# A change to a kernel

A Trainium2 kernel in raw Bass. Each change is traced through the code before it is run; then its result is given, and at the end why.

## The inputs

From the reference program:

~~~python
kernel_name = 'mk_conv_seq_d4_conv_nhwc384_r4_cfc780'
~~~

The reference program's inputs, by name, type and shape:

~~~text
x: float32 [16, 56, 56, 96]
L0_conv_mask_matrix: float32 [1024, 1, 49, 49]
L0_conv_norm1_scale: float32 [96]
L0_conv_norm1_bias: float32 [96]
L0_conv_qkv_w: float32 [96, 288]
L0_conv_qkv_b: float32 [288]
L0_conv_rel_bias_table: float32 [169, 12]
L0_conv_proj_w: float32 [96, 96]
L0_conv_proj_b: float32 [96]
L0_conv_norm2_scale: float32 [96]
L0_conv_norm2_bias: float32 [96]
L0_conv_mlp_w1: float32 [96, 384]
L0_conv_mlp_b1: float32 [384]
L0_conv_mlp_w2: float32 [384, 96]
L0_conv_mlp_b2: float32 [96]
L1_conv_norm1_w: float32 [96]
L1_conv_norm1_b: float32 [96]
L1_conv_qkv_w: float32 [96, 288]
L1_conv_qkv_b: float32 [288]
L1_conv_rel_bias_table: float32 [169, 12]
L1_conv_proj_w: float32 [96, 96]
L1_conv_proj_b: float32 [96]
L1_conv_norm2_w: float32 [96]
L1_conv_norm2_b: float32 [96]
L1_conv_mlp_w1: float32 [96, 384]
L1_conv_mlp_b1: float32 [384]
L1_conv_mlp_w2: float32 [384, 96]
L1_conv_mlp_b2: float32 [96]
L2_conv_norm1_w: float32 [96]
L2_conv_norm1_b: float32 [96]
L2_conv_qkv_w: float32 [288, 96]
L2_conv_qkv_b: float32 [288]
L2_conv_rel_bias_table: float32 [169, 12]
L2_conv_proj_w: float32 [96, 96]
L2_conv_proj_b: float32 [96]
L2_conv_norm2_w: float32 [96]
L2_conv_norm2_b: float32 [96]
L2_conv_fc1_w: float32 [384, 96]
L2_conv_fc1_b: float32 [384]
L2_conv_fc2_w: float32 [96, 384]
L2_conv_fc2_b: float32 [96]
L3_conv_ln1_g: float32 [96]
L3_conv_ln1_b: float32 [96]
L3_conv_qkv_w: float32 [96, 288]
L3_conv_qkv_b: float32 [288]
L3_conv_proj_w: float32 [96, 96]
L3_conv_proj_b: float32 [96]
L3_conv_rpb_table: float32 [169, 4]
L3_conv_ln2_g: float32 [96]
L3_conv_ln2_b: float32 [96]
L3_conv_fc1_w: float32 [96, 384]
L3_conv_fc1_b: float32 [384]
L3_conv_ln3_g: float32 [384]
L3_conv_ln3_b: float32 [384]
L3_conv_fc2_w: float32 [384, 96]
L3_conv_fc2_b: float32 [96]
~~~

## The kernel

This version passes the check below. Parts that the changes do not touch are left out, as marked.

~~~python
import numpy as np
import concourse.bass as bass
from concourse import mybir
from contextlib import ExitStack
F32 = mybir.dt.float32
ALU = mybir.AluOpType
ACT = mybir.ActivationFunctionType
AX = mybir.AxisListType
B, H, W, C = 16, 56, 56, 96
WS, SHIFT = 7, 3
N = WS * WS
NWR = H // WS
PAIRS_IMG = NWR * NWR // 2
ROW2 = 64
TOK = ROW2 + WS * WS
PAIR = 2 * N
IMGS = 4
GROUPS = B // IMGS
NP = IMGS * PAIRS_IMG
QUAD = 4
NQ = NP // QUAD
HID = 4 * C
HC = HID // 128
LAYERS = 4
EPS = 1e-5
HEADS = [12, 12, 12, 4]
KEYROW = 4 * N
TABLE = 2 * WS - 1
HALF = 54
SQUARES = 4 * QUAD * PAIR
SHIFTS = (3 * 12 + 4) * N
FIRST = 3 * PAIRS_IMG
GRP = 32
P = 128
def names(l):
    if l == 0:
        k = ["norm1_scale", "norm1_bias", "qkv_w", "qkv_b", "rel_bias_table", "proj_w", "proj_b",
             "norm2_scale", "norm2_bias", "mlp_w1", "mlp_b1", "mlp_w2", "mlp_b2"]
    elif l == 1:
        k = ["norm1_w", "norm1_b", "qkv_w", "qkv_b", "rel_bias_table", "proj_w", "proj_b",
             "norm2_w", "norm2_b", "mlp_w1", "mlp_b1", "mlp_w2", "mlp_b2"]
    elif l == 2:
        k = ["norm1_w", "norm1_b", "qkv_w", "qkv_b", "rel_bias_table", "proj_w", "proj_b",
             "norm2_w", "norm2_b", "fc1_w", "fc1_b", "fc2_w", "fc2_b"]
    else:
        k = ["ln1_g", "ln1_b", "qkv_w", "qkv_b", "rpb_table", "proj_w", "proj_b",
             "ln2_g", "ln2_b", "fc1_w", "fc1_b", "fc2_w", "fc2_b"]
    roles = ["g1", "b1", "wqkv", "bqkv", "table", "wp", "bp", "g2", "b2", "w1", "c1", "w2", "c2"]
    return {r: f"L{l}_conv_{n}" for r, n in zip(roles, k)}
class Unit:
    def __init__(self, index, count, offset=0, pairs=0, pair_count=None):
        self.base, self.count, self.offset = index, count, offset
        self.pairs, self.pair_count = pairs, pair_count
        self.static = isinstance(index, int)
    def __add__(self, d):
        return Unit(self.base, self.count, self.offset + d, self.pairs, self.pair_count)
    def __sub__(self, d):
        return self + -d
    def pair(self, d):
        return Unit(self.pairs, self.pair_count, self.offset * QUAD + d)
    @property
    def index(self):
        return self.base + self.offset
    @property
    def done(self):
        return self.count + self.offset + 1
# ... lines 67 to 77 left out
    mask = np.where(win[:, None] != win[:, :, None], -100.0, 0.0).astype(np.float32)
# ... lines 79 to 81 left out
        m[ROW2:ROW2 + N, v] = mask[2 * (v // 2) + v % 2]
    c["mask4"] = m.reshape(P, 4 * N)
    return c
def build(nc, d, x_in, out):
    ctx = ExitStack()
    with ctx:
        def sb(name, shape):
            return ctx.enter_context(nc.sbuf_tensor(name, shape, F32))
        def sem(name):
            return ctx.enter_context(nc.semaphore(name))
        x = sb("x", [PAIR, 2 * NP, C])
        mask0 = sb("mask0", [TOK, 2, QUAD, N])
# ... lines 94 to 97 left out
        neghalf = sb("neghalf", [PAIR, QUAD])
# ... lines 99 to 106 left out
        ident = sb("ident", [P, P])
        kmask = sb("kmask", [C, 4])
        average = sb("average", [PAIR, PAIR])
        wqkv = sb("wqkv", [C + 1, LAYERS * 3 * C + 2 * (P - C)])
        wp = sb("wp", [C + 1, LAYERS, C])
        w1 = sb("w1", [C + 1, LAYERS, HID])
        w2 = sb("w2", [P, LAYERS, HC, C])
        c2 = sb("c2", [P, LAYERS, C])
        gb = sb("gb", [C, LAYERS, 4])
        gb3 = sb("gb3", [P, 2, HC])
        w3 = sb("w3", [P, HC, C + 1])
        bias = [sb(f"bias{l}", [P, 1 if l == 0 else 4, HEADS[l] * N]) for l in range(LAYERS)]
        xn = sb("xn", [PAIR, QUAD, C])
        hT = sb("hT", [C + 1, QUAD, 2, N])
        QT = sb("QT", [P, 2, QUAD, PAIR])
        room = sb("room", [P, 2 * QUAD * 2 * KEYROW])
        S = sb("S", [TOK, 2, 12 * N])
        mx = sb("mx", [TOK, 2, 12])
        PT = sb("PT", [PAIR, 4, 6, 2, N])
        Vd = sb("Vd", [PAIR, QUAD, 2, HALF])
        Vbd = sb("Vbd", [PAIR, 2, QUAD, 2, 2, HALF])
        rec = sb("rec", [TOK, QUAD * 12])
        Ot = sb("Ot", [TOK, QUAD, C])
        OT = sb("OT", [C + 1, QUAD, PAIR])
        xn4 = sb("xn4", [PAIR, 2, QUAD, C])
        h4 = sb("h4", [C + 1, 2, QUAD, PAIR])
        G = sb("G", [P, 2, HC, QUAD * PAIR])
# ... lines 134 to 146 left out
        mask4 = G[:, 0, 0, 0:4 * N].rearrange("p (a b) -> p a b", a=4)
        ps = ctx.enter_context(nc.psum_tensor("ps", [P, 8, 512], F32))
        s_const = sem("const_loaded")
        s_braw = sem("bias_raw_loaded")
        s_braw0 = sem("first_bias_raw_loaded")
        s_bsec = sem("bias_raw_copied")
        s_tab = sem("bias_tables_ready")
        s_memset = sem("pads_set")
        s_x = sem("x_loaded")
        s_x0 = sem("first_images_loaded")
        s_const2 = sem("third_layer_loaded")
        s_next = sem("next_group_loaded")
        s_out = sem("x_stored")
        s_fin = sem("group_finished")
# ... lines 161 to 167 left out
        s_mask = [sem("mask_even_loaded"), sem("mask_odd_loaded")]
# ... lines 169 to 196 left out
        PT_BANK = [3, 3, 3, 4]
        O_BANK, Z_BANK, X_BANK = 5, 6, 7
# ... lines 199 to 201 left out
        LAYER_WAITS = LAYERS * NP
        LAYER_QUADS = LAYERS * NQ
        RSTD_PHASES = 2 * LAYERS - 2
        def quad_steps(eng, base, body, full=4, first=0, last=NQ):
            skew, unroll = 2, 2
            pbase = base * QUAD if isinstance(base, int) else eng.snap(base * QUAD)
            for i in range(first - skew, first + full):
                body(Unit(0, base, i, 0, pbase), i, lambda d: first <= i + d < last)
            with eng.Fori(first + full, last - skew - unroll + 1, unroll) as r:
                n = eng.snap(base + r)
                r4 = eng.snap(r * QUAD)
                n4 = eng.snap(pbase + r4)
                nc.disable_value_cache = False
                for j in range(unroll):
                    body(Unit(r, n, j, r4, n4), j, lambda d: True)
                nc.disable_value_cache = True
            for i in range(last - skew, last + skew + 1):
                body(Unit(0, base, i, 0, pbase), i, lambda d: first <= i + d < last)
        def held_steps(eng, base):
            pbase = base * QUAD if isinstance(base, int) else eng.snap(base * QUAD)
            def step(body, i, **more):
                body(Unit(0, base, i, 0, pbase), i, lambda d: 0 <= i + d < NQ, **more)
            return step
        def rolled_steps(eng, base, body, last=NQ - 2):
            first, unroll = 4, 2
            pbase = eng.snap(base * QUAD)
            with eng.Fori(first, last - unroll + 1, unroll) as r:
                n = eng.snap(base + r)
                r4 = eng.snap(r * QUAD)
                n4 = eng.snap(pbase + r4)
                nc.disable_value_cache = False
                for j in range(unroll):
                    body(Unit(r, n, j, r4, n4), j, lambda d: True)
                nc.disable_value_cache = True
        def mlp_into_attention(of_mlp, mlp, of_att, attend):
            of_mlp(mlp, NQ - 2)
            of_att(attend, -2)
            of_mlp(mlp, NQ - 1)
            of_att(attend, -1, slots=(0, 1))
            of_mlp(mlp, NQ)
            of_att(attend, -1, slots=(2, 3))
            of_mlp(mlp, NQ + 1)
        def attention_into_mlp(of_att, attend, of_mlp, mlp):
            of_att(attend, NQ - 2)
            of_att(attend, NQ - 1)
            of_mlp(mlp, -2)
            of_att(attend, NQ, slots=(0, 1, 2))
            of_mlp(mlp, -1)
            of_att(attend, NQ, slots=(3,))
            of_mlp(mlp, 0)
            of_att(attend, NQ + 1)
            of_att(attend, NQ + 2)
            for i in range(1, 4):
                of_mlp(mlp, i)
        def fill(eng, layer):
            base, attend, _, enter, norm, _ = layer(0, 0)
            enter()
            norm()
            for i in (-2, -1):
                held_steps(eng, base)(attend, i)
# ... lines 262 to 283 left out
        def images_of(part):
            return (slice(0, IMGS - 1), slice(IMGS - 1, IMGS), slice(0, IMGS))[part]
        def norm_index(g, k, part):
            return g * 4 + 2 * k + part % 2
        def norm_bank(k, part):
            return X_BANK if k == 1 and part == 0 else O_BANK
        def early(l, i):
            return i.static and i.index < 0
        def turned_at(l, i):
            bank = (4 if i.index == -1 else 0) if early(l, i) else X_BANK
            return ps[0:C, bank, 0:QUAD * PAIR]
        def keys_at(l, i):
            return ps[0:P, 1 if early(l, i) else X_BANK, 0:QUAD * PAIR]
        def queries_at(l, i):
            return ps[0:P, 0 if early(l, i) else Z_BANK, 0:QUAD * PAIR]
        def qkv_at(l, j):
            wide = C if HEADS[l] == 12 else P
            return l * 3 * C + j * wide
        def values_of(t, nh, b):
            width = C // nh + 1
            return t[:, :, b * width:(b + 1) * width]
        def outputs_of(nh):
            width = 2 * (C // nh) + 2
            return ps[0:TOK, O_BANK, 0:QUAD * width * nh // 2].rearrange("p (j b n) -> p j b n", j=QUAD, n=width)
        def stand(eng):
            eng.sem_inc(s_stand, 1)
        def waits(eng):
            def wait(s, p):
                if not (p.static and p.index < 0):
                    eng.wait_ge(s, p.done)
            return wait
        def runs(first, last):
            A = NWR
            for r in range(WS):
                if r + SHIFT < WS:
                    rows = [(slice(first * A, last * A), first * H + r + SHIFT)]
                else:
                    rows = [(slice(m * A, m * A + A - 1), m * H + r + SHIFT) for m in range(first, last)]
                    rows.append((slice(first * A + A - 1, last * A, A), first * H + r + SHIFT - WS))
                for a, row in rows:
                    for w in range(2):
                        for j in range(4):
                            cut = WS if w == 0 else WS - SHIFT
                            q = N * w + WS * r
                            col = WS * (2 * j + w) + SHIFT
                            yield slice(q, q + cut), a, j, row, col
                            if w:
                                yield slice(q + cut, q + WS), a, j, row, (col + cut) % W
        def tokens(eng, g, store, s, first=0, last=IMGS, turn=0, turns=1):
            dram = out if store else x_in
            rows_of = x[:, bass.ds((g % 2) * NP, NP), :].rearrange("p (a j) c -> p a j c", j=4)
            for n, (q, a, j, row, col) in enumerate(runs(first, last)):
                if n % turns != turn:
                    continue
                step = a.step or 1
                count = len(range(a.start, a.stop, step))
                far = bass.AP(dram.tensor, g * (IMGS * H * W * C) + (row * W + col) * C,
                              [[C, q.stop - q.start], [step * WS * W * C, count], [1, C]])
                near = rows_of[q, a, j, :]
                dst, src = (far, near) if store else (near, far)
                eng.dma_start(dst, src).then_inc(s, 16)
        def mask_quad(sp, g, q, slot):
            for w in range(2):
                src = bass.AP(d["L0_conv_mask_matrix"].tensor,
                              (g * NP + q * QUAD) * (2 * N * N) + w * N * N,
                              [[N, N], [2 * N * N, QUAD], [1, N]])
                sp.dma_start(mask0[ROW2 * w:ROW2 * w + N, slot, :, :], src).then_inc(s_mask[slot], 16)
        TOK_DMAS = len(list(runs(0, IMGS)))
        HALF_DMAS = len(list(runs(0, IMGS // 2)))
        n_const, n_const2 = [0], [0]
        def load(eng, dst, src):
            eng.dma_start(dst, src).then_inc(s_const, 16)
            n_const[0] += 16
        def load_weights(eng, l, load):
            k = names(l)
            def row(name):
                return d[k[name]].rearrange("(a n) -> a n", a=1)
            def col(name):
                return d[k[name]].rearrange("(n a) -> n a", a=1)
            dh = C // HEADS[l]
            for rows, src in ((slice(0, C), d[k["wqkv"]]), (slice(C, C + 1), row("bqkv"))):
                for j in range(2):
                    dst, part = wqkv[rows, qkv_at(l, j):qkv_at(l, j + 1)], src[:, C * j:C * (j + 1)]
                    if HEADS[l] == 4:
                        dst = dst.rearrange("c (h n) -> c h n", n=GRP)[:, :, 0:dh]
                        part = part.rearrange("c (h n) -> c h n", n=dh)
                    load(eng, dst, part)
                for a in range(2):
                    at = qkv_at(l, 2) + a * (C // 2)
                    load(eng, wqkv[rows, at:at + C // 2].rearrange("c (t n) -> c t n", n=dh),
                         src[:, 2 * C:3 * C].rearrange("c (t a n) -> c t a n", a=2, n=dh)[:, :, a, :])
            load(eng, wp[0:C, l, :], d[k["wp"]])
            load(eng, wp[C:C + 1, l, :], row("bp"))
            load(eng, w1[0:C, l, :], d[k["w1"]])
            load(eng, w1[C:C + 1, l, :], row("c1"))
            load(eng, w2[:, l, :, :], d[k["w2"]].rearrange("(c p) n -> p c n", p=P))
            load(eng, c2[:, l, :], row("c2").to_broadcast([P, C]))
            for j, n in enumerate(("g1", "b1", "g2", "b2")):
                load(eng, gb[:, l, j:j + 1], col(n))
        def stage(l):
            return room[:, 12 * N * l:12 * N * l + HEADS[l] * N]
        def load_bias(eng, l, loaded):
            nh = HEADS[l]
            for r in range(WS):
                staged = stage(l)[WS * r:WS * (r + 1), :].rearrange("p (h a b) -> p h a b", h=nh, a=WS)
                for rk in range(WS):
                    src = bass.AP(d[names(l)["table"]].tensor, (r + rk) * TABLE,
                                  [[1, WS], [TABLE * TABLE, nh], [1, WS]])
                    eng.dma_start(staged[:, :, rk, :], src).then_inc(loaded, 16)
        @block.sync
        def _(sp):
            nc.disable_value_cache = True
            tokens(sp, 0, False, s_x0, 0, IMGS // 2, turn=0, turns=2)
            tokens(sp, 0, False, s_x, IMGS // 2, IMGS, turn=0, turns=2)
            load(sp, ident[:, :], d["ident"])
            load(sp, kmask[:, :], d["kmask"])
            load(sp, average[:, :], d["average"])
            sp.wait_ge(s_memset, 1)
            for l in (0, 3):
                load_weights(sp, l, load)
            for j, n in enumerate(("L3_conv_ln3_g", "L3_conv_ln3_b")):
                for c in range(HC):
                    load(sp, gb3[:, j, c:c + 1], d[n][P * c:P * (c + 1)].rearrange("(n a) -> n a", a=1))
            load(sp, mask4[:, :, :].rearrange("p a b -> p (a b)"), d["mask4"])
            for q in range(2):
                mask_quad(sp, 0, q, q)
            for g in range(GROUPS):
                for l in range(LAYERS):
# ... lines 412 to 439 left out
                    if l == 1 and g + 1 < GROUPS:
                        if g > 0:
                            sp.wait_ge(s_out, g * (16 * TOK_DMAS))
                        tokens(sp, g + 1, False, s_x)
                    if l == 2:
                        if g + 1 < GROUPS:
                            sp.wait_ge(s_x, (g + 1) * (16 * TOK_DMAS) + 16 * HALF_DMAS)
                        sp.sem_inc(s_next, 1)
            sp.wait_ge(m_res, GROUPS * LAYER_QUADS - NQ // 2)
            stand(sp)
            tokens(sp, GROUPS - 1, True, s_out, 0, IMGS // 2)
            sp.wait_ge(s_fin, GROUPS)
            tokens(sp, GROUPS - 1, True, s_out, IMGS // 2, IMGS, turn=0, turns=2)
            sp.wait_ge(s_out, (GROUPS - 1) * (16 * TOK_DMAS) + 2 * 16 * HALF_DMAS)
            stand(sp)
        @block.gpsimd
        def _(pool):
            for t in (mask0, room, Vbd):
                pool.memset(t[:], 0.0)
            for t in (hT, OT, h4):
                pool.memset(t[:], 1.0)
            for l in range(LAYERS):
                pool.memset(bias[l][:], 0.0)
            pool.memset(wqkv[:, qkv_at(LAYERS - 1, 0):qkv_at(LAYERS - 1, 2)].rearrange("p (h n) -> p h n", n=GRP)[:, :, C // 4:GRP], 0.0)
            pool.memset(eps[:], EPS)
            pool.memset(negone[:], -1.0)
            pool.memset(neghalf[:], -0.5).then_inc(s_memset, 1)
            pool.wait_ge(s_memset, 1)
            for l in range(1, LAYERS):
                load_bias(pool, l, s_braw)
            def pool_load(eng, dst, src):
                eng.dma_start(dst, src).then_inc(s_const2, 16)
                n_const2[0] += 16
            load_weights(pool, 2, pool_load)
            pool.wait_ge(s_braw, 16 * (LAYERS - 1) * WS * WS)
            pool.wait_ge(s_braw0, 16 * WS * WS)
            for l in range(LAYERS):
                pool.dma_start(stage(l)[ROW2:ROW2 + N, :], stage(l)[0:N, :]).then_inc(s_bsec, 16)
            def layer(l, g):
                xb = 0 if isinstance(g, int) else pool.snap((g % 2) * NP, min_val=0, max_val=NP)
                base = 0 if isinstance(g, int) else pool.snap(g * LAYER_QUADS + l * NQ)
                def image_rstd(group, k, part):
                    of = images_of(part)
                    pool.wait_ge(s_nm, norm_index(group, k, part) + 1)
                    pool.tensor_tensor(irstd[:, of], ivar[:, of], neghalf[:, of], ALU.pow).then_inc(s_pow, 1)
                def norm():
                    image_rstd(0, 0, 2)
                    pool.wait_ge(s_pow, 1)
                    pool.sem_inc(s_pow, 1)
                def mean_count(first):
                    count = g * NQ + first.index // QUAD + 1
                    return count if first.static else pool.snap(count)
                def token_rstd(first, phase):
                    count = (g * RSTD_PHASES + phase) * NQ
                    count = count + first.index // QUAD if first.static else pool.snap(count + first.index // QUAD)
                    four = bass.ds(first.index, QUAD)
                    pool.tensor_tensor(rstd[:, four], mv[:, four, 1], eps[:, :], ALU.add).then_inc(s_ve, 1)
                    pool.wait_ge(s_ve, count + 1)
                    stand(pool)
                    pool.tensor_tensor(rstd[:, four], rstd[:, four], neghalf[:, :], ALU.pow).then_inc(s_rstd, 1)
                    if l == LAYERS - 1:
                        minus = mean_count(first)
                        pool.tensor_tensor(nmr[:, four], mv[:, four, 0], negone[:, :], ALU.mult).then_inc(l_neg, 1)
                        pool.wait_ge(s_rstd, count + 1)
                        pool.wait_ge(l_neg, minus)
                        stand(pool)
# ... lines 506 to 508 left out
                def masked(quad, j, s):
                    if s == 0:
                        loaded = (g * NQ + quad.index - j % 2 + 2) * 16
                        pool.wait_ge(s_mask[j % 2], loaded if quad.static else pool.snap(loaded))
                    masks_of = mask0[:, j % 2, s, :].unsqueeze(1).to_broadcast([TOK, 12, N])
                    pool.tensor_tensor(masked_bias[:, s % 2, :, :],
                                       bias[0][0:TOK, 0, :].rearrange("p (h k) -> p h k", k=N), masks_of,
                                       ALU.add).then_inc(a_mb, 1)
# ... lines 517 to 555 left out
                def enter():
                    if l == 0:
                        pool.sem_inc(a_xc, NQ)
                mwait = waits(pool)
                def mlp(i, j0, on):
# ... lines 561 to 565 left out
                    if on(1):
# ... lines 567 to 569 left out
                        b = c2[0:PAIR, l, :].unsqueeze(1).to_broadcast([PAIR, QUAD, C])
                        pool.tensor_tensor(v, v, b, ALU.add).then_inc(m_c2, 1)
                    if l < LAYERS - 1 and on(-2):
                        mwait(m_mv, i - 2)
                        token_rstd(Unit((i - 2).index * QUAD, None), 2 * l)
                    if l == LAYERS - 1 and on(0):
                        pool.wait_ge(l_sq, g * NQ + i.index + 1)
                        mwait(m_w2, i - 2)
                        pool.tensor_tensor(Gs[:, s, :], G2[:, 0, :], G2[:, 1, :], ALU.add).then_inc(l_half, 1)
                        pool.wait_ge(l_half, g * NQ + i.index + 1)
                        pool.tensor_tensor(Gs[:, s, :], Gs[:, s, :], G2[:, 2, :], ALU.add).then_inc(l_sum, 1)
                    if l == LAYERS - 1 and on(-1):
                        o = (s + 1) % 2
# ... lines 583 to 593 left out
        def _(act):
            tokens(act, 0, False, s_x0, 0, IMGS // 2, turn=1, turns=2)
            tokens(act, 0, False, s_x, IMGS // 2, IMGS, turn=1, turns=2)
            act.wait_ge(s_memset, 1)
            load_bias(act, 0, s_braw0)
            load_weights(act, 1, load)
            act.wait_ge(s_const, n_const[0])
            act.wait_ge(s_const2, n_const2[0])
            def layer(l, g):
                xb = 0 if isinstance(g, int) else act.snap((g % 2) * NP, min_val=0, max_val=NP)
                base = 0 if isinstance(g, int) else act.snap(g * LAYER_QUADS + l * NQ)
# ... lines 605 to 607 left out
                def attend(i, j, on, slots=range(QUAD)):
                    o = (j + 1) % 2
                    def key_slot(a):
                        return act.activation(
                            Kbd[:, o, :, :, a, :].rearrange("p j w n -> p (j w) n"),
                            keys_at(l, i)[0:C, :].rearrange("p (g n) -> p g n", n=N), ACT.Copy, scale=kmask[:, a:a + 1])
                    for s in slots:
                        if l == 0 and s == 0 and on(2):
# ... lines 616 to 622 left out
                            act.activation(xn[:, :, :], x[:, bass.ds(xb + ahead.index * QUAD, QUAD), :],
                                           ACT.Identity, bias=nmr[:, at], scale=vpe[:, at]).then_inc(a_xn, 1)
                        e = (s + 1) % 2
                        prior = i.pair(s - 1)
# ... lines 627 to 666 left out
                def mlp(i, j0, on):
                    s = j0 % 2
                    if on(1):
# ... lines 670 to 672 left out
                        act.activation(h4[0:C, t, :, :].rearrange("p a b -> p (a b)"),
                                       ps[0:C, t, 0:QUAD * PAIR], ACT.Identity,
                                       bias=gb[:, l, 3:4], scale=gb[:, l, 2:3]).then_inc(m_h, 1)
                    if l == LAYERS - 1 and i.static and i.index == -2:
                        act.wait_ge(l_nmr, lbase + NQ // 2)
# ... lines 678 to 690 left out
                    if on(0):
                        mwait(m_w1, i)
                        mwait(m_w2, i - 2)
                        func = ACT.Gelu_apprx_tanh if l == 0 else ACT.Gelu
                        act.activation(G[:, s, :, :], ps[:, 2:2 + HC, 0:QUAD * PAIR], func).then_inc(m_g, 1)
                        if l == LAYERS - 1:
                            mwait(m_g, i)
# ... lines 698 to 702 left out
            with act.Fori(0, GROUPS) as g:
                all_layers(act, layer, g)
            act.wait_ge(s_fin, GROUPS)
            tokens(act, GROUPS - 1, True, s_out, IMGS // 2, IMGS, turn=1, turns=2)
        @block.tensor
        def _(pe):
            pe.wait_ge(s_const, n_const[0])
            pe.wait_ge(s_const2, n_const2[0])
            pe.wait_ge(s_memset, 1)
            pe.wait_ge(s_w3, 1)
            for c in range(HC):
                pe.matmul(ps[:, 0, 0:C], share3, w3[:, c, 0:C], start=(c == 0), stop=(c == HC - 1))
# ... lines 715 to 719 left out
            def layer(l, g):
# ... lines 721 to 725 left out
                def busy(bank, times, wide=512):
                    for _ in range(times):
                        pe.matmul(ps[:, bank, 512 - wide:512], ident[:, :], w2[:, :, :, :].rearrange("p l c n -> p (l c n)")[:, 0:wide], start=True, stop=True)
                def average_of(group, k, part, n):
                    of = images_of(part)
                    pe.wait_ge(s_avg, norm_index(group, k, part) * 4 + 2 * n + 1)
                    pe.matmul(ps[0:PAIR, norm_bank(k, part), of], average[:, :], isum[:, of],
                              start=True, stop=True).then_inc(s_avg, 1)
                def norm():
                    for n in range(2):
                        busy(2, 4)
                        average_of(0, 0, 2, n)
                def attend(i, j, on, slots=range(QUAD)):
                    t, o = j % 2, (j + 1) % 2
                    def project(dst, which):
                        at = slice(qkv_at(l, which), qkv_at(l, which + 1))
                        return pe.matmul(dst[0:at.stop - at.start, :], wqkv[:, at],
                                         hT[:, :, :, :].rearrange("p j w n -> p (j w n)"), start=True, stop=True)
# ... lines 744 to 861 left out
                def first(p, t, bank):
                    mwait(m_xn, p)
                    for j in range(QUAD):
                        last = pe.transpose(ps[0:C, bank, PAIR * j:PAIR * (j + 1)], xn4[:, t, j, :], ident[0:PAIR, 0:PAIR])
                    last.then_inc(m_t, 1)
# ... lines 867 to 894 left out
        def _(dve):
            def stats(u, half, at, n, t, bn):
                stand(dve)
                for j in range(n):
                    last = dve.bn_stats(bst[:, t, j, :], x[:, half + (at + j), :])
                last.then_inc(bn, 1)
            def aggregate(u, n, t, bn, ag):
                dve.wait_ge(bn, u.done)
                stand(dve)
                for j in range(n):
                    last = dve.bn_aggr(agg[:, t, j, :], bst[:, t, j, :])
                last.then_inc(ag, 1)
            def keep(u, at, n, t, ag, kept):
                dve.wait_ge(ag, u.done)
                dve.tensor_copy(mv[:, bass.ds(at, n), :], agg[:, t, 0:n, :]).then_inc(kept, 1)
            def all_stats(u, half, at, n, t, bn, ag, kept):
                stats(u, half, at, n, t, bn)
                aggregate(u, n, t, bn, ag)
                keep(u, at, n, t, ag, kept)
            def load_stats(i, j, on):
                if on(0):
                    stats(i, 0, i.index * QUAD, QUAD, j % 2, x_bn)
                if on(-1):
                    aggregate(i - 1, QUAD, (j + 1) % 2, x_bn, x_agg)
                    keep(i - 1, (i - 1).index * QUAD, QUAD, (j + 1) % 2, x_agg, x_mv)
            dve.wait_ge(s_x0, 16 * HALF_DMAS)
            quad_steps(dve, 0, load_stats, 2, 0, NQ // 2)
            dve.wait_ge(s_x, 16 * HALF_DMAS)
            quad_steps(dve, 0, load_stats, 2, NQ // 2, NQ)
            dve.wait_ge(s_memset, 1)
            dve.wait_ge(s_const, n_const[0])
            dve.wait_ge(s_const2, n_const2[0])
            dve.memset(share3, 1.0 / HID)
            dve.memset(w3[:, :, C], 1.0 / HID)
            for c in range(HC):
# ... lines 930 to 934 left out
            dve.tensor_tensor(w3[:, :, 0:C], w3[:, :, 0:C], ps[:, 0, 0:C].unsqueeze(1).to_broadcast([P, HC, C]),
                              ALU.subtract)
            dve.tensor_tensor(c2[:, LAYERS - 1, :], c2[:, LAYERS - 1, :], ps[:, 1, 0:C], ALU.add).then_inc(s_w3, 1)
            dve.wait_ge(s_braw, 16 * (LAYERS - 1) * WS * WS)
            dve.wait_ge(s_braw0, 16 * WS * WS)
            dve.wait_ge(s_bsec, 16 * LAYERS)
            for l in range(LAYERS):
                nh = HEADS[l]
                for v in range(1 if l == 0 else 4):
                    for w in range(2):
                        r = slice(ROW2 * w, ROW2 * w + N)
                        dst = bias[l][r, v, :].rearrange("p (h k) -> p h k", k=N)
                        src = stage(l)[r, :].rearrange("p (h k) -> p h k", k=N)[:, :, ::-1]
                        if l == 0:
                            last = dve.tensor_copy(dst, src)
                        else:
                            last = dve.tensor_tensor(dst, src, mask4[r, v, :].unsqueeze(1).to_broadcast([N, nh, N]),
                                                     ALU.add)
                last.then_inc(s_tab, 1)
            dve.wait_ge(s_tab, LAYERS)
            def layer(l, g):
                known_group = isinstance(g, int)
                xb = 0 if known_group else dve.snap((g % 2) * NP, min_val=0, max_val=NP)
# ... lines 958 to 965 left out
                def image_views(part):
                    of = images_of(part)
                    means = mv[:, :, 0].rearrange("p (i a) -> p i a", i=IMGS)[:, of, :]
                    dev = vpe[:, :].rearrange("p (i a) -> p i a", i=IMGS)[:, of, :]
                    pairs = slice(of.start * PAIRS_IMG, of.stop * PAIRS_IMG)
                    imb = imean[:, of].unsqueeze(2).to_broadcast([PAIR, of.stop - of.start, PAIRS_IMG])
                    return of, means, dev, pairs, imb
                def image_sums(group, k, part):
                    of, means, _, _, _ = image_views(part)
                    done = FIRST // QUAD if part == 0 else NQ
                    if k:
                        dve.wait_ge(a_mv, base + done)
                    else:
                        dve.wait_ge(x_mv, group * NQ + done)
                    stand(dve)
                    dve.reduce_sum(isum[:, of], means, axis=AX.X).then_inc(s_avg, 1)
                def image_squares(group, k, part):
                    of, means, dev, pairs, imb = image_views(part)
                    at, ch = norm_index(group, k, part) * 4, norm_index(group, k, part) * 6
                    dve.wait_ge(s_avg, at + 2)
                    stand(dve)
                    dve.tensor_copy(imean[:, of], ps[0:PAIR, norm_bank(k, part), of]).then_inc(s_chain, 1)
# ... lines 988 to 999 left out
                def image_var(group, k, part):
                    of, means, _, _, imb = image_views(part)
                    dve.wait_ge(s_avg, norm_index(group, k, part) * 4 + 4)
                    stand(dve)
                    dve.tensor_scalar(ivar[:, of], ps[0:PAIR, norm_bank(k, part), of], EPS, None,
                                      ALU.add).then_inc(s_nm, 1)
                    dve.tensor_copy(means, imb).then_inc(s_chain, 1)
                def image_scale(group, k, part):
                    of, _, dev, pairs, _ = image_views(part)
                    dve.wait_ge(s_pow, norm_index(group, k, part) + 1)
                    stand(dve)
                    dve.tensor_copy(dev, irstd[:, of].unsqueeze(2).to_broadcast(
                        [PAIR, of.stop - of.start, PAIRS_IMG])).then_inc(s_chain, 1)
                    dve.wait_ge(s_chain, norm_index(group, k, part) * 6 + 6)
                    stand(dve)
                    if k == 0:
                        dve.scalar_tensor_tensor(nmr[:, pairs], mv[:, pairs, 0], -1.0, vpe[:, pairs], ALU.mult,
                                                 ALU.mult).then_inc(s_nmr, 1)
                    stand(dve)
                def norm():
                    image_sums(0, 0, 2)
                    image_squares(0, 0, 2)
                    image_var(0, 0, 2)
                    image_scale(0, 0, 2)
                    dve.wait_ge(s_nmr, 1)
                    for s, n in ((s_avg, 4), (s_chain, 6), (s_nm, 1), (s_nmr, 1)):
                        dve.sem_inc(s, n)
                scale = vpe if l == 0 else rstd
                def normed(dst, p):
                    return dve.tensor_scalar(dst, x[:, xb + p, :], mv[:, p, 0:1], scale[:, bass.ds(p, 1)],
                                             ALU.subtract, ALU.mult)
                Ops = outputs_of(nh)
                def enter():
                    if l not in (0, 3):
                        return
                    dve.memset(Vd[:, :, :, 0:blocks * (dh + 1)].rearrange("p j a (t n) -> p (j a) t n", n=dh + 1)[:, :, :, dh],
                               1.0).then_inc(s_vones, 1)
                def clear():
                    dve.memset(ps[:, O_BANK, :], 1.0).then_inc(s_ones, 1)
                    dve.wait_ge(s_ones, g * LAYERS + l + 1)
                    stand(dve)
# ... lines 1041 to 1105 left out
                def mlp(i, j0, on):
# ... lines 1107 to 1166 left out
                    if not last_layer and on(-1):
# ... lines 1168 to 1171 left out
                        dve.tensor_tensor(v, ps[0:PAIR, 6 + o, 0:QUAD * C].rearrange("p (a c) -> p a c", c=C), v,
                                          ALU.add).then_inc(m_res, 1)
                        mwait(m_res, p)
                        all_stats(p, xb, p.index * QUAD, QUAD, 2 + o, m_bn, m_agg, m_mv)
# ... lines 1176 to 1195 left out
_CONST = constants()
def kernel(**inputs):
# ... lines 1198 to 1201 left out
    def give(name, a):
        a = np.ascontiguousarray(a)
        arrays[name + "_dram"] = a
        d[name] = nc.dram_tensor(name + "_dram", a.shape, mybir.dt.from_np(a.dtype), kind="ExternalInput").ap()
    for name, a in inputs.items():
        a = np.asarray(a)
        if name.endswith("_table"):
            a = a.T
        if name in ("L2_conv_qkv_w", "L2_conv_proj_w", "L2_conv_fc1_w", "L2_conv_fc2_w"):
            a = a.T
        give(name, a)
    for name, a in _CONST.items():
        give("k_" + name, a)
        d[name] = d.pop("k_" + name)
    out = nc.dram_tensor("out_0_dram", (B, H, W, C), F32, kind="ExternalOutput").ap()
    build(nc, d, d["x"], out)
    r = _run(nc, [arrays], core_ids=[0])
    return r.results[0]["out_0_dram"]
~~~

## The check

Each version is built for the chip and then run in the instruction-level simulator with its race detector on. The run must end, and the outputs must be finite and agree with the reference within bounds. A version can fail by a data race, a semaphore race, a deadlock, NaN or inf, wrong values, a read of memory that it has not written, or a refusal by the build. The simulator fills memory that was never written with NaN and refuses most reads of bytes that still belong to an earlier tile.

## Change 1, to the kernel above

~~~diff
--- before.py
+++ after.py
@@ -82,6 +82,51 @@
         m[ROW2:ROW2 + N, v] = mask[2 * (v // 2) + v % 2]
     c["mask4"] = m.reshape(P, 4 * N)
     return c
+def index_of_bias():
+    at = np.stack(np.meshgrid(np.arange(WS), np.arange(WS), indexing="ij")).reshape(2, -1)
+    rel = at[:, :, None] - at[:, None, :] + WS - 1
+    return rel[0] * TABLE + rel[1]
+def to_windows(x):
+    x = np.roll(x, (-SHIFT, -SHIFT), axis=(1, 2)).reshape(GROUPS, IMGS, NWR, WS, 4, 2, WS, C)
+    return x.transpose(0, 5, 3, 6, 1, 2, 4, 7).reshape(GROUPS, PAIR, NP * C)
+def from_windows(y):
+    y = y.reshape(GROUPS, 2, WS, WS, IMGS, NWR, 4, C).transpose(0, 4, 5, 2, 6, 1, 3, 7)
+    return np.roll(y.reshape(B, H, W, C), (SHIFT, SHIFT), axis=(1, 2))
+def packed(inputs):
+    out = {"x": to_windows(inputs["x"])}
+    m = inputs["L0_conv_mask_matrix"].reshape(B * PAIRS_IMG, 2, N, N).transpose(1, 2, 0, 3)
+    out["mask"] = m.reshape(2, N, B * PAIRS_IMG * N)
+    qkv, p, m1, m2, last, gains, bias = [], [], [], [], [], [], []
+    for l in range(LAYERS):
+        w = {r: inputs[n] for r, n in names(l).items()}
+        if l == 2:
+            w = {r: a.T if r in ("wqkv", "wp", "w1", "w2") else a for r, a in w.items()}
+        full = np.concatenate([w["wqkv"], w["bqkv"][None]])
+        dh = C // HEADS[l]
+        for j in range(2):
+            part = full[:, C * j:C * (j + 1)]
+            if HEADS[l] == 4:
+                part = np.pad(part.reshape(C + 1, 4, dh), ((0, 0), (0, 0), (0, GRP - dh))).reshape(C + 1, P)
+            qkv.append(part)
+        v = full[:, 2 * C:].reshape(C + 1, HEADS[l] // 2, 2, dh)
+        qkv.append(v.transpose(0, 2, 1, 3).reshape(C + 1, C))
+        p.append(np.concatenate([w["wp"], w["bp"][None]]))
+        m1.append(np.concatenate([w["w1"], w["c1"][None]]))
+        m2.append(w["w2"].reshape(HC, P, C).transpose(1, 0, 2).reshape(P, HC * C))
+        last.append(w["c2"])
+        gains += [w["g1"], w["b1"], w["g2"], w["b2"]]
+        t = w["table"][index_of_bias()].transpose(0, 2, 1).reshape(N, HEADS[l] * N)
+        rows = np.zeros((P, HEADS[l] * N), np.float32)
+        rows[0:N], rows[ROW2:ROW2 + N] = t, t
+        bias.append(rows)
+    out["wqkv"] = np.concatenate(qkv, axis=1)
+    out["wp"], out["w1"], out["w2"] = (np.concatenate(a, axis=1) for a in (p, m1, m2))
+    out["c2"] = np.concatenate(last)[None]
+    out["gb"] = np.stack(gains, axis=1)
+    out["gb3"] = np.concatenate([inputs[n].reshape(HC, P).T for n in ("L3_conv_ln3_g", "L3_conv_ln3_b")], axis=1)
+    out["bias0"] = bias[0]
+    out["bias"] = np.concatenate(bias[1:], axis=1)
+    return out
 def build(nc, d, x_in, out):
     ctx = ExitStack()
     with ctx:
@@ -148,13 +193,10 @@
         ps = ctx.enter_context(nc.psum_tensor("ps", [P, 8, 512], F32))
         s_const = sem("const_loaded")
         s_braw = sem("bias_raw_loaded")
-        s_braw0 = sem("first_bias_raw_loaded")
-        s_bsec = sem("bias_raw_copied")
         s_tab = sem("bias_tables_ready")
         s_memset = sem("pads_set")
         s_x = sem("x_loaded")
         s_x0 = sem("first_images_loaded")
-        s_const2 = sem("third_layer_loaded")
         s_next = sem("next_group_loaded")
         s_out = sem("x_stored")
         s_fin = sem("group_finished")
@@ -312,99 +354,39 @@
                 if not (p.static and p.index < 0):
                     eng.wait_ge(s, p.done)
             return wait
-        def runs(first, last):
-            A = NWR
-            for r in range(WS):
-                if r + SHIFT < WS:
-                    rows = [(slice(first * A, last * A), first * H + r + SHIFT)]
-                else:
-                    rows = [(slice(m * A, m * A + A - 1), m * H + r + SHIFT) for m in range(first, last)]
-                    rows.append((slice(first * A + A - 1, last * A, A), first * H + r + SHIFT - WS))
-                for a, row in rows:
-                    for w in range(2):
-                        for j in range(4):
-                            cut = WS if w == 0 else WS - SHIFT
-                            q = N * w + WS * r
-                            col = WS * (2 * j + w) + SHIFT
-                            yield slice(q, q + cut), a, j, row, col
-                            if w:
-                                yield slice(q + cut, q + WS), a, j, row, (col + cut) % W
         def tokens(eng, g, store, s, first=0, last=IMGS, turn=0, turns=1):
             dram = out if store else x_in
-            rows_of = x[:, bass.ds((g % 2) * NP, NP), :].rearrange("p (a j) c -> p a j c", j=4)
-            for n, (q, a, j, row, col) in enumerate(runs(first, last)):
-                if n % turns != turn:
+            for image in range(first, last):
+                if image % turns != turn:
                     continue
-                step = a.step or 1
-                count = len(range(a.start, a.stop, step))
-                far = bass.AP(dram.tensor, g * (IMGS * H * W * C) + (row * W + col) * C,
-                              [[C, q.stop - q.start], [step * WS * W * C, count], [1, C]])
-                near = rows_of[q, a, j, :]
+                at = slice(image * PAIRS_IMG, (image + 1) * PAIRS_IMG)
+                far = dram[g, :, at.start * C:at.stop * C]
+                near = x[:, (g % 2) * NP + at.start:(g % 2) * NP + at.stop, :].rearrange("p a c -> p (a c)")
                 dst, src = (far, near) if store else (near, far)
                 eng.dma_start(dst, src).then_inc(s, 16)
         def mask_quad(sp, g, q, slot):
             for w in range(2):
-                src = bass.AP(d["L0_conv_mask_matrix"].tensor,
-                              (g * NP + q * QUAD) * (2 * N * N) + w * N * N,
-                              [[N, N], [2 * N * N, QUAD], [1, N]])
-                sp.dma_start(mask0[ROW2 * w:ROW2 * w + N, slot, :, :], src).then_inc(s_mask[slot], 16)
-        TOK_DMAS = len(list(runs(0, IMGS)))
-        HALF_DMAS = len(list(runs(0, IMGS // 2)))
-        n_const, n_const2 = [0], [0]
+                at = (g * NP + q * QUAD) * N
+                src = d["mask"][w, :, bass.ds(at, QUAD * N)]
+                sp.dma_start(mask0[ROW2 * w:ROW2 * w + N, slot, :, :].rearrange("p a b -> p (a b)"), src).then_inc(s_mask[slot], 16)
+        TOK_DMAS = IMGS
+        HALF_DMAS = IMGS // 2
+        n_const = [0]
         def load(eng, dst, src):
             eng.dma_start(dst, src).then_inc(s_const, 16)
             n_const[0] += 16
-        def load_weights(eng, l, load):
-            k = names(l)
-            def row(name):
-                return d[k[name]].rearrange("(a n) -> a n", a=1)
-            def col(name):
-                return d[k[name]].rearrange("(n a) -> n a", a=1)
-            dh = C // HEADS[l]
-            for rows, src in ((slice(0, C), d[k["wqkv"]]), (slice(C, C + 1), row("bqkv"))):
-                for j in range(2):
-                    dst, part = wqkv[rows, qkv_at(l, j):qkv_at(l, j + 1)], src[:, C * j:C * (j + 1)]
-                    if HEADS[l] == 4:
-                        dst = dst.rearrange("c (h n) -> c h n", n=GRP)[:, :, 0:dh]
-                        part = part.rearrange("c (h n) -> c h n", n=dh)
-                    load(eng, dst, part)
-                for a in range(2):
-                    at = qkv_at(l, 2) + a * (C // 2)
-                    load(eng, wqkv[rows, at:at + C // 2].rearrange("c (t n) -> c t n", n=dh),
-                         src[:, 2 * C:3 * C].rearrange("c (t a n) -> c t a n", a=2, n=dh)[:, :, a, :])
-            load(eng, wp[0:C, l, :], d[k["wp"]])
-            load(eng, wp[C:C + 1, l, :], row("bp"))
-            load(eng, w1[0:C, l, :], d[k["w1"]])
-            load(eng, w1[C:C + 1, l, :], row("c1"))
-            load(eng, w2[:, l, :, :], d[k["w2"]].rearrange("(c p) n -> p c n", p=P))
-            load(eng, c2[:, l, :], row("c2").to_broadcast([P, C]))
-            for j, n in enumerate(("g1", "b1", "g2", "b2")):
-                load(eng, gb[:, l, j:j + 1], col(n))
+        STAGED = sum(HEADS[1:]) * N
         def stage(l):
-            return room[:, 12 * N * l:12 * N * l + HEADS[l] * N]
-        def load_bias(eng, l, loaded):
-            nh = HEADS[l]
-            for r in range(WS):
-                staged = stage(l)[WS * r:WS * (r + 1), :].rearrange("p (h a b) -> p h a b", h=nh, a=WS)
-                for rk in range(WS):
-                    src = bass.AP(d[names(l)["table"]].tensor, (r + rk) * TABLE,
-                                  [[1, WS], [TABLE * TABLE, nh], [1, WS]])
-                    eng.dma_start(staged[:, :, rk, :], src).then_inc(loaded, 16)
+            return room[:, sum(HEADS[1:l]) * N:sum(HEADS[1:l + 1]) * N]
         @block.sync
         def _(sp):
             nc.disable_value_cache = True
             tokens(sp, 0, False, s_x0, 0, IMGS // 2, turn=0, turns=2)
             tokens(sp, 0, False, s_x, IMGS // 2, IMGS, turn=0, turns=2)
-            load(sp, ident[:, :], d["ident"])
-            load(sp, kmask[:, :], d["kmask"])
             load(sp, average[:, :], d["average"])
-            sp.wait_ge(s_memset, 1)
-            for l in (0, 3):
-                load_weights(sp, l, load)
-            for j, n in enumerate(("L3_conv_ln3_g", "L3_conv_ln3_b")):
-                for c in range(HC):
-                    load(sp, gb3[:, j, c:c + 1], d[n][P * c:P * (c + 1)].rearrange("(n a) -> n a", a=1))
-            load(sp, mask4[:, :, :].rearrange("p a b -> p (a b)"), d["mask4"])
+            load(sp, w1[:, :, :].rearrange("p l n -> p (l n)"), d["w1"])
+            load(sp, c2[:, :, :].rearrange("p l n -> p (l n)"), d["c2"].to_broadcast([P, LAYERS * C]))
+            load(sp, gb3[:, :, :].rearrange("p j c -> p (j c)"), d["gb3"])
             for q in range(2):
                 mask_quad(sp, 0, q, q)
             for g in range(GROUPS):
@@ -454,27 +436,11 @@
             stand(sp)
         @block.gpsimd
         def _(pool):
-            for t in (mask0, room, Vbd):
-                pool.memset(t[:], 0.0)
-            for t in (hT, OT, h4):
-                pool.memset(t[:], 1.0)
-            for l in range(LAYERS):
-                pool.memset(bias[l][:], 0.0)
-            pool.memset(wqkv[:, qkv_at(LAYERS - 1, 0):qkv_at(LAYERS - 1, 2)].rearrange("p (h n) -> p h n", n=GRP)[:, :, C // 4:GRP], 0.0)
             pool.memset(eps[:], EPS)
             pool.memset(negone[:], -1.0)
-            pool.memset(neghalf[:], -0.5).then_inc(s_memset, 1)
-            pool.wait_ge(s_memset, 1)
-            for l in range(1, LAYERS):
-                load_bias(pool, l, s_braw)
-            def pool_load(eng, dst, src):
-                eng.dma_start(dst, src).then_inc(s_const2, 16)
-                n_const2[0] += 16
-            load_weights(pool, 2, pool_load)
-            pool.wait_ge(s_braw, 16 * (LAYERS - 1) * WS * WS)
-            pool.wait_ge(s_braw0, 16 * WS * WS)
-            for l in range(LAYERS):
-                pool.dma_start(stage(l)[ROW2:ROW2 + N, :], stage(l)[0:N, :]).then_inc(s_bsec, 16)
+            pool.memset(neghalf[:], -0.5)
+            pool.memset(mask0[:], 0.0).then_inc(s_memset, 1)
+            pool.wait_ge(s_memset, 2)
             def layer(l, g):
                 xb = 0 if isinstance(g, int) else pool.snap((g % 2) * NP, min_val=0, max_val=NP)
                 base = 0 if isinstance(g, int) else pool.snap(g * LAYER_QUADS + l * NQ)
@@ -594,11 +560,17 @@
         def _(act):
             tokens(act, 0, False, s_x0, 0, IMGS // 2, turn=1, turns=2)
             tokens(act, 0, False, s_x, IMGS // 2, IMGS, turn=1, turns=2)
-            act.wait_ge(s_memset, 1)
-            load_bias(act, 0, s_braw0)
-            load_weights(act, 1, load)
+            load(act, ident[:, :], d["ident"])
+            load(act, kmask[:, :], d["kmask"])
+            load(act, wqkv[:, :], d["wqkv"])
+            load(act, gb[:, :, :].rearrange("p l j -> p (l j)"), d["gb"])
+            load(act, wp[:, :, :].rearrange("p l n -> p (l n)"), d["wp"])
+            load(act, w2[:, :, :, :].rearrange("p l c n -> p (l c n)"), d["w2"])
+            load(act, bias[0][:, 0, :], d["bias0"])
+            load(act, mask4[:, :, :].rearrange("p a b -> p (a b)"), d["mask4"])
+            act.dma_start(room[:, 0:STAGED], d["bias"]).then_inc(s_braw, 16)
             act.wait_ge(s_const, n_const[0])
-            act.wait_ge(s_const2, n_const2[0])
+            act.wait_ge(s_memset, 2)
             def layer(l, g):
                 xb = 0 if isinstance(g, int) else act.snap((g % 2) * NP, min_val=0, max_val=NP)
                 base = 0 if isinstance(g, int) else act.snap(g * LAYER_QUADS + l * NQ)
@@ -707,8 +679,7 @@
         @block.tensor
         def _(pe):
             pe.wait_ge(s_const, n_const[0])
-            pe.wait_ge(s_const2, n_const2[0])
-            pe.wait_ge(s_memset, 1)
+            pe.wait_ge(s_memset, 2)
             pe.wait_ge(s_w3, 1)
             for c in range(HC):
                 pe.matmul(ps[:, 0, 0:C], share3, w3[:, c, 0:C], start=(c == 0), stop=(c == HC - 1))
@@ -917,13 +888,14 @@
                 if on(-1):
                     aggregate(i - 1, QUAD, (j + 1) % 2, x_bn, x_agg)
                     keep(i - 1, (i - 1).index * QUAD, QUAD, (j + 1) % 2, x_agg, x_mv)
+            for t in (hT, OT, h4):
+                dve.memset(t[:], 1.0)
+            dve.memset(Vbd[:], 0.0).then_inc(s_memset, 1)
             dve.wait_ge(s_x0, 16 * HALF_DMAS)
             quad_steps(dve, 0, load_stats, 2, 0, NQ // 2)
             dve.wait_ge(s_x, 16 * HALF_DMAS)
             quad_steps(dve, 0, load_stats, 2, NQ // 2, NQ)
-            dve.wait_ge(s_memset, 1)
             dve.wait_ge(s_const, n_const[0])
-            dve.wait_ge(s_const2, n_const2[0])
             dve.memset(share3, 1.0 / HID)
             dve.memset(w3[:, :, C], 1.0 / HID)
             for c in range(HC):
@@ -935,23 +907,15 @@
             dve.tensor_tensor(w3[:, :, 0:C], w3[:, :, 0:C], ps[:, 0, 0:C].unsqueeze(1).to_broadcast([P, HC, C]),
                               ALU.subtract)
             dve.tensor_tensor(c2[:, LAYERS - 1, :], c2[:, LAYERS - 1, :], ps[:, 1, 0:C], ALU.add).then_inc(s_w3, 1)
-            dve.wait_ge(s_braw, 16 * (LAYERS - 1) * WS * WS)
-            dve.wait_ge(s_braw0, 16 * WS * WS)
-            dve.wait_ge(s_bsec, 16 * LAYERS)
-            for l in range(LAYERS):
+            dve.wait_ge(s_braw, 16)
+            for l in range(1, LAYERS):
                 nh = HEADS[l]
-                for v in range(1 if l == 0 else 4):
-                    for w in range(2):
-                        r = slice(ROW2 * w, ROW2 * w + N)
-                        dst = bias[l][r, v, :].rearrange("p (h k) -> p h k", k=N)
-                        src = stage(l)[r, :].rearrange("p (h k) -> p h k", k=N)[:, :, ::-1]
-                        if l == 0:
-                            last = dve.tensor_copy(dst, src)
-                        else:
-                            last = dve.tensor_tensor(dst, src, mask4[r, v, :].unsqueeze(1).to_broadcast([N, nh, N]),
-                                                     ALU.add)
-                last.then_inc(s_tab, 1)
-            dve.wait_ge(s_tab, LAYERS)
+                for v in range(4):
+                    last = dve.tensor_tensor(bias[l][:, v, :].rearrange("p (h k) -> p h k", k=N),
+                                             stage(l).rearrange("p (h k) -> p h k", k=N),
+                                             mask4[:, v, :].unsqueeze(1).to_broadcast([P, nh, N]), ALU.add)
+            last.then_inc(s_tab, 1)
+            dve.wait_ge(s_tab, 1)
             def layer(l, g):
                 known_group = isinstance(g, int)
                 xb = 0 if known_group else dve.snap((g % 2) * NP, min_val=0, max_val=NP)
@@ -1203,17 +1167,12 @@
         a = np.ascontiguousarray(a)
         arrays[name + "_dram"] = a
         d[name] = nc.dram_tensor(name + "_dram", a.shape, mybir.dt.from_np(a.dtype), kind="ExternalInput").ap()
-    for name, a in inputs.items():
-        a = np.asarray(a)
-        if name.endswith("_table"):
-            a = a.T
-        if name in ("L2_conv_qkv_w", "L2_conv_proj_w", "L2_conv_fc1_w", "L2_conv_fc2_w"):
-            a = a.T
+    for name, a in packed({k: np.asarray(a) for k, a in inputs.items()}).items():
         give(name, a)
     for name, a in _CONST.items():
         give("k_" + name, a)
         d[name] = d.pop("k_" + name)
-    out = nc.dram_tensor("out_0_dram", (B, H, W, C), F32, kind="ExternalOutput").ap()
+    out = nc.dram_tensor("out_0_dram", (GROUPS, PAIR, NP * C), F32, kind="ExternalOutput").ap()
     build(nc, d, d["x"], out)
     r = _run(nc, [arrays], core_ids=[0])
-    return r.results[0]["out_0_dram"]
+    return from_windows(np.asarray(r.results[0]["out_0_dram"]))
~~~

### Trace

1. The hunks in order.
- Host: `index_of_bias`, `to_windows`, `from_windows` and `packed` lay out x, mask and weights on the host.
- Semaphores `s_braw0`, `s_bsec` and `s_const2` go.
- `tokens` becomes one DMA per image. `mask_quad` reads `d["mask"]`. `TOK_DMAS` becomes 4 and `HALF_DMAS` 2. `stage(l)` covers l = 1..3 only.
- SP: loads are now `average`, `w1`, `c2`, `gb3`. `sp.wait_ge(s_memset, 1)` is removed. `mask_quad` for q = 0, 1 stays.
- Pool: memsets of `room`, `Vbd`, `hT`, `OT`, `h4`, `bias` and the `wqkv` pads go. `mask0` is memset last and increments `s_memset`; Pool then waits for 2.
- Act: eight `s_const` loads, plus `room[:, 0:STAGED]` on `s_braw`. It waits on `s_const` and on `s_memset` for 2.
- PE waits `s_memset` for 2.
- DVE: memsets `hT`, `OT`, `h4`, `Vbd` and increments `s_memset`; its own wait on `s_memset` goes. The bias build covers l = 1..3, and `s_tab` counts 1.
- Kernel tail: inputs come from `packed`, and the output shape is (4, 98, 12288).

2. Host layout. NWR = 8, PAIRS_IMG = 32, NP = 128, NQ = 32. `to_windows` gives axes (group, w, r, c, image, window row, j, C), so the partition is 49w + 7r + c and the pair is 32·image + 4·row + j. The removed code used q = N·w + WS·r with a·4 + j, which is the same. The inverse transpose (0,4,5,2,6,1,3,7) restores (group, image, row, r, j, w, c, C) and rolls back by +3. These agree.

3. Widths. `wqkv` has 4·288 + 2·32 = 1216 columns. `packed` gives 3·288 + (128 + 128 + 96) = 1216. `w1` is [97, 1536] against 4·384. `gb` is 16 columns against LAYERS·4. `gb3` is [128, 6], with HC = 384/128 = 3. The bias staging is (12 + 12 + 4)·49 = 1372 floats, and `room` holds 2·4·2·196 = 3136. All fit.

4. Bias values. The old source reads table index (r + rk, c + ck) and the DVE reverses k, giving r + 6 − rk. `index_of_bias` gives at_q − at_k + 6, and the transpose puts heads between q and k. These are the same numbers. Padding rows 49..63 are zero in the new staging; the values that `mask4` adds there depend on `constants`, which is partly left out.

5. Counts on `s_const`. SP has 4 loads and Act 8, in all 12·16 = 192. SP and Pool are built before Act, so `n_const[0]` is 192 at Act's wait, and at PE's and DVE's. For `s_x0`, image 0 comes from SP and image 1 from Act, in all 32, which equals 16·HALF_DMAS. `s_x` likewise reaches 32 for images 2 and 3. `s_braw` reaches 16 from one DMA. The final store wait is 3·64 + 64 = 256, and the final group's stores give 2 + 1 + 1 DMAs. These close.

6. `s_memset` to 2. Pool adds 1 on `pool.memset(mask0[:], 0.0).then_inc(s_memset, 1)`, and DVE adds 1 on `dve.memset(Vbd[:], 0.0).then_inc(s_memset, 1)`. The value 2 needs both. The DVE memsets precede every DVE wait, so nothing circular arises: DVE increments without depending on Pool.

7. Who relied on the removed waits? DVE drops `dve.wait_ge(s_memset, 1)`. Its printed uses of constants are immediates (`EPS`, −1.0), and the buffers `hT`, `OT`, `h4`, `Vbd` it clears itself. Pool reads `bias[0]` in `masked`, loaded by Act's DMA. Pool first passes `pool.wait_ge(s_nm, ...)` in `image_rstd`, DVE increments `s_nm` after its `s_const` wait, and so the read is ordered.

8. SP dropped its wait as well. Which SP destinations does another engine clear? `average`, `w1`, `c2` and `gb3` are cleared by nobody now. `mask0` is still cleared by Pool over its whole extent, [113, 2, 4, 49].

9. Following SP to `mask_quad`. In order SP has: `tokens(...)` twice, four `load` calls, then
`for q in range(2): mask_quad(sp, 0, q, q)`.
The printed body of `tokens` holds only `eng.dma_start(dst, src).then_inc(s, 16)`, `load` holds only a DMA, and `mask_quad` holds `sp.dma_start(mask0[ROW2 * w:ROW2 * w + N, slot, :, :]...).then_inc(s_mask[slot], 16)`. No `wait_ge` stands anywhere on SP before these four DMAs. Trips: q = 0 writes slot 0 at partitions 0..48 and 64..112; q = 1 writes slot 1 at the same partitions. Every one of those bytes is also written by `pool.memset(mask0[:], 0.0)`.

10. Does anything on Pool order the memset ahead? Pool's four memsets begin at once, and its increment is seen only by waits on `s_memset`, which are now on Pool, Act and PE. SP has none. In the other direction, the memset waits for nothing, so the DMA is not ordered ahead either. The Trainium skill's overview says engines run in parallel and synchronise only through semaphores, and that unsynchronised access to the same memory is a real hazard. The SP queue's six or so earlier DMAs do not hold the later ones behind Pool.

11. Is it benign by timing? If the memset lands after a mask DMA, the first masks become zeros. If it lands before, the values are right. Both are writes to the same SBUF bytes with no order, so a race detector has a pair on any schedule, whatever values result. Before the change, `sp.wait_ge(s_memset, 1)` stood ahead of `load_weights`, and the `mask0` memset preceded that increment on Pool.

12. Remaining places. `room` is no longer zeroed past column 1372. Whether the key tiles or squares read unwritten parts depends on views and writers left out, so nothing is claimed; the shown `key_slot` writes all of its 96 partitions per slot. Act's DMA to `room` has no other printed early writer. `mask4` aliases `G`, is loaded on `s_const`, and is read by DVE after 192. Hidden waits on `s_tab` cannot be judged.

13. Weighing. Layout, counts and new operands hold up. The certain fault is the pair of writes to `mask0`: the Pool memset against SP's four mask DMAs at the kernel's very start, with the only ordering wait deleted. It is met before any layer runs, ahead of any doubt about `room`. The forecast is a data race on `mask0`.

Verdict before the run: it fails with a data race (chance of passing: 4 in 100).

### Result

The version failed with a data race.

~~~text
RaceCondition: Single-core race (core 0)
WRITE(mask0) without proper synchronization with prior op WRITE(mask0) which is Pool instruction #8, but this WRITE is only synchronized with Pool instructions through #4. The current op is SDMA packets on HWDGE queue of SP (qSPDynamicHW) engines 0,1,2,3,4,5,6 (#6 on engine 0).
Prior Instruction I-1617 :  PL Memset out=[dt.float32@mask0_set:[[392, 113], [1, 392]]] mode=Const constant=0  update:S[pads_set]++1
Current Instruction I-58 :  SP DMACopy out=[dt.float32@mask0_set:[[392, 49], [1, 196]]] in=[dt.float32@mask_dram_set:[[25088, 49], [1, 196]]] queue=qSPDynamicHW mode=Copy oob_is_err=True cce_op=AluOpType.bypass single_packet=False ant_dge_precooked=True  update:S[mask_even_loaded]+=16
~~~

## Trying a fix

Steps 9 and 10 found it: Pool instruction #8, I-1617, is the `mask0` memset behind `pads_set`; I-58 is SP's `mask_even_loaded` DMA, synchronized with Pool only through #4. SP needs both `s_memset` increments before `mask_quad`; later waits cannot order these DMAs.

~~~diff
--- before.py
+++ after.py
@@ -388,4 +388,5 @@
             load(sp, c2[:, :, :].rearrange("p l n -> p (l n)"), d["c2"].to_broadcast([P, LAYERS * C]))
             load(sp, gb3[:, :, :].rearrange("p j c -> p (j c)"), d["gb3"])
+            sp.wait_ge(s_memset, 2)
             for q in range(2):
                 mask_quad(sp, 0, q, q)
~~~

Pool and DVE each add 1 to `s_memset`, so the count 2 proves that the `mask0` memset has finished, whichever engine is first. Both increments precede any wait on SP's later work, so no cycle forms. Both slots and both halves are covered. The remaining risk is a second fault in left-out code, likely a reader of `room` or a wait on `s_tab`; the other printed counts close. Chance of passing: 77 in 100.

The patched version passed the check.

The run confirms that the race on `mask0` is gone and that the check reports no second fault in it; the patched version was not run on a chip. The patch cures the fault. It orders slightly more than the fault needs: the count 2 also makes SP's mask DMAs wait for DVE's memsets of `hT`, `OT`, `h4` and `Vbd`, which they do not need. The risk named for `room` and `s_tab` was a guess at left-out lines, marked as likely.

## Why change 1 failed

The rule is the one that the Trainium skill's overview gives: engines run in parallel and only a semaphore orders them. In the passing kernel `sp.wait_ge(s_memset, 1)` stood before these DMAs, and on Pool the memset of `mask0` stood before the increment that it counted.

A chip is exposed too: a memset landing after the DMA would zero the first masks. How often it would is not run.

The trace in hindsight. The forecast before the run was right. Step 9 decided it by finding no wait on SP before the four DMAs, and step 10 by finding nothing on Pool that orders the memset. Step 12 left open, on left-out lines, whether the parts of `room` past column 1372 are read unwritten; the patched version does not zero `room` either and passes, so the simulator reports no such read. What `mask4` adds in the padding rows of step 4 stays unprinted; the pass shows only that it does not spoil the outputs in the simulator. Layout, widths and counts in steps 2, 3 and 5 recompute the same: 1216, 1372 of 3136, 192, 256.

To carry over. When a change removes a semaphore wait because most of what it guarded is gone, list every later access on that queue that shares bytes with an access on another engine, where at least one of the two writes, and check that some chain of waits still orders each pair; here one pair was left without order, the memset of `mask0` and the mask DMAs.
